# A change to a kernel

A Trainium2 kernel in raw Bass. Each change is traced through the code before it is run; then its result is given, and at the end why.

## The inputs

From the reference program:

~~~python
kernel_name = 'mk_vit_tower_cls_d1_tok_img4096_r4_efc593'
~~~

The reference program's inputs, by name, type and shape:

~~~text
x: float32 [64, 128, 64, 2]
cls_tok: float32 [1, 1, 1024]
L0_tok_log_dt: float32 [128]
L0_tok_B: float32 [128, 64, 2]
L0_tok_inv_A_real: float32 [128, 64]
L0_tok_A_imag: float32 [128, 64]
L0_attn_w_down: float32 [128, 1024]
L0_attn_b_down: float32 [128]
L0_attn_w_up: float32 [1024, 128]
L0_attn_b_up: float32 [1024]
L0_attn_gate1: float32 []
L0_attn_hy_in_w: float32 [552, 128]
L0_attn_hy_conv_w: float32 [288, 1, 7]
L0_attn_hy_conv_b: float32 [288]
L0_attn_hy_dt_bias: float32 [4]
L0_attn_hy_A_log: float32 [4]
L0_attn_hy_D: float32 [4]
L0_attn_hy_fcD_w: float32 [4, 256]
L0_attn_hy_norm_w: float32 [256]
L0_attn_hy_out_w: float32 [128, 256]
L0_ffn_base_W: float32 [1024, 1024]
L0_ffn_base_b: float32 [1024]
L0_ffn_router_W: float32 [15, 1024]
L0_ffn_router_b: float32 [15]
L0_ffn_A: float32 [8, 16, 1024]
L0_ffn_B: float32 [8, 1024, 16]
L0_ffn_expert_map: int32 [15]
~~~

## The kernel

This version passes the check below. Parts that the changes do not touch are left out, as marked.

~~~python
from contextlib import ExitStack
import numpy as np
import concourse.bass as bass
from concourse import mybir
F32 = mybir.dt.float32
F32R = mybir.dt.float32r
I32 = mybir.dt.int32
ALU = mybir.AluOpType
ACT = mybir.ActivationFunctionType
AX = mybir.AxisListType
P = 128
PI = float(np.pi)
# ... lines 13 to 20 left out
    def after(self, eng, n, j=None):
# ... lines 22 to 25 left out
def build(nc, x, cls_tok, log_dt, tok_B, inv_A_real, A_imag, w_down, b_down, w_up, b_up, gate1, in_w,
          conv_w, conv_b, dt_bias, A_log, hy_D, fcD_w, norm_w, out_w, base_W, base_b, router_W, router_b,
          lora_A, lora_B, expert_map, out, pairs=64):
    CS, NHT, NST, _ = x.shape
    DM, HID = w_down.shape
    KC = HID // P
    DIN = out_w.shape[1]
    NH = A_log.shape[0]
    HD = DIN // NH
    DST = (conv_w.shape[0] - DIN) // 2
    TAPS = conv_w.shape[2]
    NE, RK, _ = lora_A.shape
# ... lines 38 to 44 left out
    TILES = pairs + 1
    CLS = pairs
    with ExitStack() as keep:
        def sb(name, shape, dt=F32, ctx=None):
            return (ctx or keep).enter_context(nc.sbuf_tensor(name, shape, dt))
        def sem(name):
            return keep.enter_context(nc.semaphore(name))
# ... lines 52 to 55 left out
        Dbc = lone[:, 10:14]
# ... lines 57 to 76 left out
        w_hi = sb("w_hi", [P, KC, FW], F32R)
        w_lo = sb("w_lo", [P, KC, FW], F32R)
        wdT = sb("wdT", [P, KC, DM])
        wu_hi = sb("wu_hi", [P, HID], F32R)
        wu_lo = sb("wu_lo", [P, HID], F32R)
        lb_hi = sb("lb_hi", [P, HID], F32R)
        lb_lo = sb("lb_lo", [P, HID], F32R)
# ... lines 84 to 92 stand in the diff
        m_gt = sb("m_gt", [P, CS])
        up_sel = sb("up_sel", [P, P], F32R)
        base_sel = sb("base_sel", [P, P], F32R)
        biases = sb("biases", [P, HID], F32R)
        rbias = sb("rbias", [P, NR])
        onehot = sb("onehot", [P, NE, NR])
# ... lines 99 to 101 left out
        TP, TJR, TSR = slice(0, 16), slice(16, 32), slice(32, 35)
        TQ, TJI, TSI = slice(35, 51), slice(51, 67), slice(67, 70)
# ... lines 104 to 113 left out
        with ExitStack() as early:
            stage = [sb(f"stage{k}", [P, HID], F32, early)[:, :] for k in range(4)]
        XHI = sb("XHI", [P, 2, KC, P], F32R)
        XLO = sb("XLO", [P, 2, KC, P], F32R)
        HCH = 16
        CHUNKS = NHT // HCH
# ... lines 120 to 126 left out
        s_kept, s_near, s_turn, s_sin, s_exp, s_vals, s_tab = (sem(n) for n in ("s_kept", "s_near", "s_turn", "s_sin", "s_exp", "s_vals", "s_tab"))
        s_wt, s_hi, s_lo = sem("s_wt"), sem("s_hi"), sem("s_lo")
        banks = [keep.enter_context(nc.psum_tensor(f"bank{i}", [P, 512], F32)) for i in range(5)]
        bXYZ = keep.enter_context(nc.psum_tensor("bXYZ", [P, 1536], F32))
        banks += [bXYZ[:, 512 * k:512 * (k + 1)] for k in range(3)]
        stage += [HB[:, k, :] for k in range(2)]
        NS = len(stage)
        pieces = [("d", 0), ("b", 0)] + [("w", o) for o in range(4)] + [("u", 0)] + [("w", o) for o in range(4, KC)] + \
                 [("A", 0), ("r", 0)]
        s_ld = [sem(f"s_ld{i}") for i in range(NS)]
        loaded, count = [], [0] * NS
        for n, (kind, _) in enumerate(pieces):
            count[n % NS] += 16 * (NE if kind == "b" else 1)
            loaded.append(count[n % NS])
        def weight_job(n, g):
# ... lines 142 to 150 left out
            hi, lo = (wu_hi, wu_lo) if kind == "u" else (lb_hi, lb_lo)
            hi, lo = (w[:, 512 * g:512 * g + 512].rearrange("p (a b) -> p a b", a=4) for w in (hi, lo))
# ... lines 153 to 157 left out
        def load(eng, n):
# ... lines 159 to 163 left out
            eng.dma_start(dst, dram[kind](o)).then_inc(s_ld[n % NS], 16)
        def angles(dve, c):
            hs = slice(c * HCH, (c + 1) * HCH)
            every = [P, HCH, NL]
            dve.tensor_tensor(frac[:, :, :], lsp[:, :].unsqueeze(1).broadcast_to(every),
                              omt[:, hs].unsqueeze(2).broadcast_to(every), ALU.mult).then_inc(s_near, 1)
            dve.wait_ge(s_near, 2 * c + 1)
            dve.tensor_scalar(fall[:, :, :], frac[:, :, :], ROUND, None, ALU.add).then_inc(s_near, 1)
            dve.wait_ge(s_near, 2 * c + 2)
            dve.scalar_tensor_tensor(frac[:, :, :], fall[:, :, :], ROUND, frac[:, :, :], ALU.subtract,
                                     ALU.subtract).then_inc(s_turn, 1)
            dve.wait_ge(s_turn, 2 * c + 1)
            dve.tensor_tensor(fall[:, :, :], lst[:, :].unsqueeze(1).broadcast_to(every),
                              sig[:, hs].unsqueeze(2).broadcast_to(every), ALU.mult).then_inc(s_turn, 1)
        def waves(act, c):
            act.wait_ge(s_turn, 2 * c + 1)
            if c:
                act.wait_ge(s_kept, 16 * c)
            act.activation(tab[:, :, NL:2 * NL], frac[:, :, :], ACT.Sin, scale=-TURN).then_inc(s_sin, 1)
            act.wait_ge(s_sin, 3 * c + 1)
            act.activation(frac[:, :, :], frac[:, :, :], ACT.Abs).then_inc(s_sin, 1)
            act.wait_ge(s_sin, 3 * c + 2)
            act.activation(tab[:, :, 0:NL], frac[:, :, :], ACT.Sin, scale=-TURN, bias=half_pi[:, 0:1]).then_inc(s_sin, 1)
        def falls(act, c):
            act.wait_ge(s_turn, 2 * c + 2)
            act.activation(fall[:, :, :], fall[:, :, :], ACT.Exp).then_inc(s_exp, 1)
        def values(dve, c):
            dve.wait_ge(s_sin, 3 * c + 3)
            dve.wait_ge(s_exp, c + 1)
            both = tab[:, :, :].rearrange("p h (r n) -> p h r n", r=2)
            dve.tensor_tensor(both, both, fall[:, :, :].unsqueeze(2).broadcast_to([P, HCH, 2, NL]), ALU.mult).then_inc(s_vals, 1)
        def products(pool, c):
            hs = slice(c * HCH, (c + 1) * HCH)
            al, be = (t[:, hs].unsqueeze(2).broadcast_to([P, HCH, 16]) for t in (alp, bet))
            Vr, Vi = tab[:, :, TP], tab[:, :, TQ]
            ib, ia, rb = frac[:, :, 0:16], frac[:, :, 16:32], fall[:, :, 0:16]
            TT = pool.tensor_tensor
            pool.wait_ge(s_vals, c + 1)
            TT(ib, Vi, be, ALU.mult).then_inc(s_tab, 1)
            TT(ia, Vi, al, ALU.mult).then_inc(s_tab, 1)
            TT(rb, Vr, be, ALU.mult).then_inc(s_tab, 1)
            pool.wait_ge(s_tab, 6 * c + 3)
            TT(Vr, Vr, al, ALU.mult).then_inc(s_tab, 1)
            pool.wait_ge(s_tab, 6 * c + 4)
            TT(Vr, Vr, ib, ALU.add).then_inc(s_tab, 1)
            TT(Vi, rb, ia, ALU.subtract).then_inc(s_tab, 1)
        def keep_tables(sp, c):
            sp.wait_ge(s_tab, 6 * c + 6)
            sp.dma_start(tables[c * HCH // 2:(c + 1) * HCH // 2].rearrange("t f b k -> f t b k"),
                         tab[:, :, :].rearrange("f (t b) k -> f t b k", b=2)).then_inc(s_kept, 16)
        with ExitStack() as tmp:
# ... lines 215 to 219 left out
            fc_s = ts("fc_s", [NH, DIN])
# ... lines 221 to 228 left out
            bias_s = ts("bias_s", [P, HID])
# ... lines 230 to 245 left out
            def tsem(name):
                return tmp.enter_context(nc.semaphore(name))
# ... lines 248 to 251 left out
            s_bias, s_sel = tsem("s_bias"), tsem("s_sel")
            s_dup, s_par, s_tdt, s_exps = tsem("s_dup"), tsem("s_par"), tsem("s_tdt"), tsem("s_exps")
            s_sg, s_om, s_trig = tsem("s_sg"), tsem("s_om"), tsem("s_trig")
            s_albe, s_chain, s_first_wt, s_first_hi = tsem("s_albe"), tsem("s_chain"), tsem("s_first_wt"), tsem("s_first_hi")
            jobs = [([inw_s[:, 2, :], inw_s[:, 3, :]], P, wx[:, :].rearrange("p (a b) -> p a b", a=2), None, 1.0, -1),
# ... lines 257 to 269 stand in the diff
            def _(sp):
                def small(dst, src):
                    sp.dma_start(dst, src).then_inc(s_small, 16)
                sp.dma_start(ldt[:, :], log_dt.unsqueeze(0).broadcast_to([P, NHT])).then_inc(s_first, 16)
# ... lines 274 to 285 left out
                small(nw[:, 1:2], norm_w[P:DIN].unsqueeze(1))
# ... lines 287 to 290 left out
                small(bias_s[UP_ROWS, :], b_up.unsqueeze(0).broadcast_to([64, HID]))
                small(bias_s[BASE_ROWS, :], base_b.unsqueeze(0).broadcast_to([64, HID]))
                small(rbias[:, :], router_b.unsqueeze(0).broadcast_to([P, NR]))
                small(emap[:, :], expert_map.unsqueeze(0).broadcast_to([P, NR]))
                small(dtb[:, :], dt_bias.unsqueeze(0).broadcast_to([P, NH]))
                small(alog[:, :], A_log.unsqueeze(0).broadcast_to([P, NH]))
# ... lines 297 to 312 stand in the diff
                keep_tables(sp, 0)
            @block.gpsimd
            def _(pool):
# ... lines 316 to 320 left out
                for t in (ident, earlier0, later0):
                    pool.memset(t[:, :], 0.0).then_inc(s_pool, 1)
                pool.wait_ge(s_pool, 4)
                pool.affine_select(out=ident[:, :], in_=ident[:, :], compare_op=ALU.not_equal, fill=1.0,
# ... lines 325 to 343 left out
                for k, (sel, row) in enumerate(((up_sel, 0), (up_sel, 32), (base_sel, 64), (base_sel, 96))):
# ... lines 345 to 351 left out
                def link(ins):
                    links[0] += 1
                    ins.then_inc(s_chain, 1)
                    pool.wait_ge(s_chain, links[0])
# ... lines 356 to 371 stand in the diff
                pe.wait_ge(s_dup, 4)
                for k in range(4):
                    ins = pe.transpose(banks[7][:, k * P:(k + 1) * P], dup[:, k, :, :].rearrange("p a b -> p (a b)"),
                                       ident[:, :])
                ins.then_inc(s_par, 1)
                pe.wait_ge(s_small, 16 * NSMALL)
                for k, (src, m, _, lo, _, n) in enumerate(jobs):
                    if n >= 0:
                        pe.wait_ge(s_ld[n % NS], loaded[n])
                    if k >= RING:
                        pe.wait_ge(s_first_hi, k - RING + 1)
# ... lines 383 to 386 left out
            def _(act):
# ... lines 388 to 408 left out
                act.activation(biases[:, :], bias_s[:, :], ACT.Copy).then_inc(s_bias, 1)
                for k, (src, m, dst, lo, scale, n) in enumerate(jobs):
                    act.wait_ge(s_first_wt, k + 1)
                    cols = banks[k % RING][:, 0:len(src) * m].rearrange("p (a b) -> p a b", b=m)
                    act.activation(dst, cols, ACT.Copy, scale=scale).then_inc(s_first_hi, 1)
            @block.vector
            def _(dve):
                cnt = [0]
                def link(ins):
                    cnt[0] += 1
                    ins.then_inc(s_dve, 1)
                    dve.wait_ge(s_dve, cnt[0])
# ... lines 421 to 433 left out
                for k, src in enumerate((ai_s[:, :], ar_s[:, :], b_s[:, :, 0], b_s[:, :, 1])):
                    dve.tensor_copy(dup[:, k, :, :], src.unsqueeze(2).broadcast_to([P, NST, 2])).then_inc(s_dup, 1)
# ... lines 436 to 504 left out
                put("g4", TT(V["t3"], V["al"], V["t0"], ALU.mult))
                after("g2")
                put("Gr", TT(V["Gr"], V["Gr"], V["Gi"], ALU.subtract))
                after("g4")
# ... lines 509 to 512 left out
                after("al0", "Gi")
                put("al", STT(V["al"], V["t1"], odcm2[:, 0:1], V["al"], ALU.mult, ALU.add))
                after("be0")
# ... lines 516 to 521 stand in the diff
                link(dve.reciprocal(al1[:, :], gate[:, :]))
                link(TS(be1[:, :], al1[:, :], -1.0, 1.0, ALU.mult, ALU.add))
                link(TS(al1[:, :], al1[:, :], 1.0, None, ALU.add))
# ... lines 525 to 528 left out
        XHT = sb("XHT", [P, KC, P])
# ... lines 530 to 536 left out
        CX = sb("CX", [P, 2, 4, CS])
        CB = sb("CB", [P, 2, CS])
        XS = sb("XS", [P, 2 * 4 * CS])
        BT = sb("BT", [DST, 4 * CS])
        CT = sb("CT", [DST, 4 * CS])
# ... lines 542 to 557 left out
        DD = sb("DD", [P, 2 * NH])
# ... lines 559 to 563 left out
        PW = sb("PW", [P, NE, NR])
        WE = sb("WE", [P, NE])
        HW = sb("HW", [P, P])
        bO = banks[0:3]
        bR = banks[2]
        SPLIT = (0, C1, C2, HID)
        RH, RL = HC, HC + P
        HT = slice(HC + FW - HID, HC + FW - HID + P)
# ... lines 572 to 585 stand in the diff
        S = {}
        for n, c in per.items():
            c, unit = c if isinstance(c, tuple) else (c, 1)
# ... lines 589 to 593 left out
        def wait_carry(eng, t, p):
            if not (isinstance(t, int) and t < 0):
# ... lines 596 to 599 left out
        def inc(ins, name):
            ins.then_inc(S[name].sem, S[name].unit)
        def wait(eng, n, **at):
            for name, j in at.items():
                S[name].after(eng, n, j)
        def apart(eng):
            eng.nop(nofuse=True)
        def active(i, lag, count):
            return (not isinstance(i, int)) or 0 <= i - lag < count
        def v3(ap, b):
            return ap.rearrange("p (a b) -> p a b", b=b)
        def decays(d, part):
            return AS[:, part, d, :, :].bitcast(F32).rearrange("p a h -> p (a h)").unsqueeze(2) \
# ... lines 613 to 628 stand in the diff
            with nc.Fori(LOOP_FROM, LOOP_TO, 2, engines=[eng.engine], hint_back_edge=eng in (nc.vector, nc.scalar)) as m:
                for u in range(2):
# ... lines 631 to 633 left out
        with nc.Block() as block:
            @block.sync
            def _(sp):
# ... lines 637 to 643 stand in the diff
                        wait_carry(sp, i - 2, p)
                        sp.dma_start(T[:, p, :], cls_tok[0].broadcast_to([P, HID])).then_inc(S["cls_in"].sem, 16)
# ... lines 646 to 656 left out
                    if active(i, 0, TILES):
# ... lines 658 to 660 left out
                        sp.dma_start(dst[:, HID:HID + P], U[:, p, 0, :]).then_inc(carry[p], 16)
                        wait(sp, i, tt=1)
# ... lines 663 to 673 stand in the diff
                def at(dram, t):
                    return dram[t] if isinstance(t, int) else dram[bass.ds(t, 1)].rearrange("a f k -> (a f) k")
                def load_x(t, p):
                    wait(sp, t - 2, xt=1, xswap=1, v1=1, wr=1, v2=1, wi=2)
                    apart(sp)
                    if isinstance(t, int) and t <= CHUNKS:
                        sp.wait_ge(s_kept, 16 * (2 * t // HCH + 1))
                    tb = tables[t] if isinstance(t, int) else tables[bass.ds(t, 1)].rearrange("a f b k -> (a f) b k")
# ... lines 682 to 687 left out
                def store(t, p):
# ... lines 689 to 693 left out
                    for b in range(2):
                        row = t * 2 + b + 1
                        dst = out[:, row, :] if isinstance(t, int) else out[:, bass.ds(row, 1), :].rearrange("c a d -> c (a d)")
# ... lines 697 to 701 left out
            def _(pool):
                def body(i, p):
                    A, A1, D = active(i, 0, CLS), active(i, 0, TILES), active(i, 4, TILES)
                    H, G = active(i, 1, TILES + 2), active(i, 2, TILES + 2)
# ... lines 706 to 712 stand in the diff
                            wait(pool, i - 1, xt=1)
                            apart(pool)
                            xi = XI[:, p, :].rearrange("p (n r) -> p n r", r=2)
                            inc(pool.tensor_copy(XSW[:, :, :], xi[:, :, ::-1]), "xswap")
                    def kernel_q():
                        if A:
                            wait_x(pool, i, p)
                            wait(pool, i - 1, vsum=1)
                            inc(pool.tensor_tensor(V2[:, :, :, :], TB[:, p, :, TQ].unsqueeze(2).broadcast_to([P, 2, 16, 16]),
                                                   TB[:, p, :, TJI].unsqueeze(3).broadcast_to([P, 2, 16, 16]), ALU.mult), "v2")
# ... lines 723 to 734 left out
                    def gram_back():
                        if G:
                            wait(pool, r, g4=2)
                            wait(pool, r - 1, ns=1)
                            dtB = SP16["dt"][:, 1, :, :].unsqueeze(3).broadcast_to([P, 2, NH, CS])
                            inc(pool.tensor_tensor(NB[:, :, :].rearrange("p (a h) t -> p a h t", a=2),
# ... lines 741 to 747 stand in the diff
                    def root_y():
                        if G:
# ... lines 750 to 773 left out
                    def decays_back(part):
                        if H:
                            wait(pool, q, asp=2)
                            wait(pool, r, seg=1)
# ... lines 778 to 807 left out
            def _(act):
                def copy(dst, src, name, scale=1.0):
                    inc(act.activation(dst, src, ACT.Copy, scale=scale), name)
                def body(i, p):
                    A, A1 = active(i, 0, CLS), active(i, 0, TILES)
                    D, E = active(i, 4, TILES), active(i, 5, TILES)
                    H, G = active(i, 1, TILES + 2), active(i, 2, TILES + 2)
# ... lines 815 to 833 stand in the diff
                            wait(act, q, pin=1 if c < 2 else 3)
                            wait(act, q - 1, trx=1, gram=1)
                            if c < 2:
                                src = bX[:, :].rearrange("p (c g t) -> p c g t", c=2, g=4)[:, c]
                                inc(act.activation(CX[:, c], src, ACT.Identity, bias=cb[:, c:c + 1],
                                                   scale=cw[:, c, TAPS - 1:TAPS]), "conv0")
                            else:
                                src = bY[:, 0:2 * CS].rearrange("p (g t) -> p g t", g=2)
# ... lines 842 to 871 left out
                    def gated_hi():
                        if D:
                            wait(act, td, gt=1)
                            wait(act, td - 1, up=2)
                            copy(GTS[:, 0, :], GT[:, :], "gth")
                    def keep_x():
                        if A:
                            wait(act, i, xt=1)
                            wait(act, i - 1, wr=1, wi=2)
                            copy(XTC[:, :, :, :].rearrange("p a b c -> p (a b c)"), bK[:, 0:256], "xtc")
                    def keep_xs():
# ... lines 883 to 889 stand in the diff
                            inc(act.activation(EX[:, :, :].rearrange("p a b -> p (a b)"), bZ[:, :], ACT.Exp), "ex")
                    def keep_h(b, h):
                        if A:
# ... lines 893 to 895 left out
                            copy(T[CS * b:CS * (b + 1), p, HALF * h:HALF * (h + 1)], bK[CS * h:CS * (h + 1), :], "hev")
# ... lines 897 to 901 left out
                    def squares(a):
                        if G:
                            wait(act, r, yz=1)
                            wait(act, r - 1, ms=1)
                            if a:
                                wait(act, r, sq=1)
                            inc(act.activation(SQ[:, :], v3(XD[:, :, :].rearrange("p a b -> p (a b)"), 256)[:, a, :],
                                               ACT.Square, accum_out=SSQ[:, a:a + 1]), "sq")
                    def keep_y():
                        if G:
                            wait(act, r, tyn=1, mm=1)
# ... lines 913 to 919 left out
                    def exp_dt():
                        if H:
                            wait(act, q, dtc=2)
                            inc(act.activation(SP16["u"][:, :, :, :], SP16["a"][:, :, :, :], ACT.Exp), "edt")
                    def silu_z():
                        if H:
                            wait(act, q, pin=3, dtc=1)
                            wait(act, r, yz=1)
# ... lines 928 to 933 left out
                    def silu_x():
                        if H:
                            wait(act, q, conv=NCONV)
                            cx = CX[:, :, :, :].rearrange("p a b c -> p (a b c)")
                            inc(act.activation(cx, cx, ACT.Silu), "xs")
                    def silu_bc(k):
                        if H:
                            wait(act, q, cbc=TAPS - 1)
                            wait(act, r, gram=1)
# ... lines 943 to 945 left out
                    def split_hi(g):
                        if D:
                            wait(act, td, tr2=g + 1)
                            wait(act, td - 2, o=3)
                            copy(XHI[:, p, 4 * g:4 * g + 4, :], v3(bT[:, :], P), "xhi")
# ... lines 951 to 956 left out
                    weight_hi(0)
                    weight_hi(1)
                    weight_hi(2)
# ... lines 960 to 965 stand in the diff
                    keep_h(0, 0)
                    keep_h(0, 1)
# ... lines 968 to 1005 left out
            def _(dve):
                TT, TS, STT = dve.tensor_tensor, dve.tensor_scalar, dve.scalar_tensor_tensor
                def body(i, p):
                    A, A1 = active(i, 0, CLS), active(i, 0, TILES)
                    D, E = active(i, 4, TILES), active(i, 5, TILES)
                    H, G = active(i, 1, TILES + 2), active(i, 2, TILES + 2)
                    q, r, td, te = i - 1, i - 2, i - 4, i - 5
# ... lines 1013 to 1029 stand in the diff
                            if s == 1:
                                wait(dve, q, conv0=2)
                            else:
                                wait(dve, q, conv=2 * (s - 2) + c + 1)
                            src = bX[:, :].rearrange("p (c g t) -> p c g t", c=2, g=4)[:, c]
                            k = TAPS - 1 - s
                            inc(STT(CX[:, c, :, s:CS], src[:, :, 0:CS - s], cw[:, c, k:k + 1], CX[:, c, :, s:CS],
                                    ALU.mult, ALU.add), "conv")
                    def softplus(j):
# ... lines 1039 to 1041 left out
                        if j > 0:
                            wait(dve, q, dtc=j)
                        if j == 0:
                            wait(dve, q, conv0=4)
                            wait(dve, q - 1, nb=1)
# ... lines 1047 to 1066 left out
                        elif j == 11:
                            wait(dve, q - 1, nb=1)
# ... lines 1069 to 1083 left out
                    def shift_real():
                        if A:
                            wait(dve, i, xtc=1)
                            wait(dve, i - 1, km=2)
                            inc(TT(W[:, :, 1:4, :], XTC[:, 0, :, :].unsqueeze(2).broadcast_to([P, 2, 3, CS]),
                                   TB[:, p, :, TSR].unsqueeze(3).broadcast_to([P, 2, 3, CS]), ALU.mult), "wr")
                    def shift_sum():
                        if A:
                            wait(dve, i, wi=1, wr=1)
# ... lines 1093 to 1101 stand in the diff
                            else:
                                ins = TT(GB[:, :, 0:CS - 1], gr[:, :, 1:CS],
                                         m_gt[:, 0:CS - 1].unsqueeze(1).broadcast_to([P, 2, CS - 1]), ALU.mult)
# ... lines 1105 to 1114 stand in the diff
                            wait(dve, r - 1, outp=1, mm=1)
                            dtF = SP16["dt"][:, 0, :, :].unsqueeze(3).broadcast_to([P, 2, NH, CS])
                            inc(TT(NF[:, :, :].rearrange("p (a h) t -> p a h t", a=2),
                                   GF[:, :, :].unsqueeze(2).broadcast_to([P, 2, NH, CS]), dtF, ALU.mult), "nf")
                    def gram_sum():
                        if G:
                            wait(dve, r, nf=1, nb=1)
                            inc(TT(NF[:, :, :], NF[:, :, :], NB[:, :, :], ALU.add), "ns")
                    def mix_matrix():
                        if G:
                            wait(dve, r, ns=1, ex=1)
                            wait(dve, r - 1, yy=1)
                            inc(TT(Mt[:, :, :], NF[:, :, :], EX[:, :, :], ALU.mult), "mm")
                    def add_skip():
                        if G:
                            wait(dve, r, yy=1, xd=1)
                            inc(TT(xd, bX[:, :], xd, ALU.add), "y1")
                    def times_z():
                        if G:
                            wait(dve, r, y1=1, sz=1)
                            inc(TT(xd, xd, SZ[:, :], ALU.mult), "yz")
                    def mean_square():
                        if G:
                            wait(dve, r, sq=2)
# ... lines 1139 to 1247 left out
                    def decays_forth(part):
                        if H:
                            wait(dve, q, asp=part + 1)
                            wait(dve, r, seg=1)
                            inc(TT(RF[:, part, :, :], m_lt[:, :].unsqueeze(1).broadcast_to([P, 2 * NH, CS]),
                                   decays(0, part), ALU.mult), "rf")
                    def split_decays(part):
                        if H:
                            if part == 0:
                                wait(dve, q, dtc=NDT)
                                wait(dve, r, rb=2, rf=2)
# ... lines 1259 to 1262 left out
                    def final(h):
                        if E:
# ... lines 1265 to 1267 left out
                            c = slice(SPLIT[h], SPLIT[h + 1])
                            inc(TT(HB[:, 1 - p, c], bO[h][:, 0:SPLIT[h + 1] - SPLIT[h]], HB[:, 1 - p, c], ALU.add), "fin")
                    def add_base():
                        if E:
                            wait(dve, te, rt=1)
                            inc(TT(HB[:, 1 - p, C2:HID], bR[:, 0:HC], HB[:, 1 - p, C2:HID], ALU.add), "fin")
                    weight_lo(0)
                    weight_lo(1)
                    weight_lo(2)
# ... lines 1277 to 1282 stand in the diff
                    gram_forth()
                    gram_sum()
                    mix_matrix()
# ... lines 1286 to 1357 left out
            def _(pe):
                mm, tr = pe.matmul, pe.transpose
                def body(i, p):
                    A, A1 = active(i, 0, CLS), active(i, 0, TILES)
                    D, E = active(i, 4, TILES), active(i, 5, TILES)
# ... lines 1363 to 1378 stand in the diff
                            pe.wait_ge(s_lo, JOBS)
                    def ffn(c0, c1, bank, ks):
                        for k in ks:
                            for n, (xs_, ws) in enumerate(((XHI, w_hi), (XHI, w_lo), (XLO, w_hi))):
                                ins = mm(bank[:, 0:c1 - c0], xs_[:, 1 - p, k, :], ws[:, k, c0:c1],
                                         start=(c0 == C2 and k == 0 and n == 0), stop=(c0 == C2 and k == KC - 1 and n == 2))
# ... lines 1385 to 1449 left out
                    def bT_free(user):
                        if user == TURN_D:
                            wait(pe, min(i, CLS) if isinstance(i, int) else i, xte=2)
# ... lines 1453 to 1457 left out
                        else:
                            wait(pe, td - 1, xlo=2)
                            wait(pe, min(i - 1, CLS) if isinstance(i, int) else i - 1, xte=2)
# ... lines 1461 to 1487 left out
                    def project_x():
                        if H:
                            u_ready()
                            wait(pe, r, y1=1)
# ... lines 1492 to 1494 left out
                    def project_bc():
                        if H:
                            wait(pe, min(q, TILES - 1) if isinstance(i, int) else q, gelu=1)
# ... lines 1498 to 1502 left out
                    def project_z():
                        if H:
                            wait(pe, min(q, TILES - 1) if isinstance(i, int) else q, gelu=1)
                            wait(pe, r, yte=1, u2=1)
                            wait(pe, td, gt=1)
                            for a in range(2):
                                ins = mm(zd[:, a, :], U[:, 1 - p, a, :], wz[:, :], start=True, stop=True)
                            inc(ins, "pin")
                    def u_ready():
                        wait(pe, min(q, TILES - 1) if isinstance(i, int) else q, gelu=1)
# ... lines 1513 to 1536 stand in the diff
                        if G:
                            wait(pe, r, rf=2, rb=2, sz=1)
                            for a in range(2):
                                for n, (m, dec) in enumerate(((earlier, RF), (earlier, RF), (later, RB), (later, RB))):
                                    ins = mm(bZ[:, 256 * a:256 * (a + 1)], m[:, :],
                                             dec[:, n % 2, NH * a:NH * (a + 1), :].rearrange("p h t -> p (h t)"),
                                             start=(n == 0), stop=(n == 3))
# ... lines 1544 to 1550 stand in the diff
                                    rows = slice(CS * b, CS * (b + 1))
                                    ins = mm(bX[rows, HD * k:HD * (k + 1)], Mt[rows, k, :], XS[rows, HD * k:HD * (k + 1)],
                                             start=True, stop=True)
                            inc(ins, "yy")
                    def turn_y():
                        if G:
                            wait(pe, r, yn=2, ex=1)
                            for c in range(2):
                                for a in range(2):
                                    ins = tr(bZ[:, (2 * c + a) * P:(2 * c + a + 1) * P],
                                             XD[:, NH * a + 2 * c:NH * a + 2 * c + 2, :].rearrange("p a b -> p (a b)"),
                                             ident[:, :])
# ... lines 1563 to 1569 stand in the diff
                            inc(ins, "outp")
                    weights_made()
                    weight_turn(0)
                    weight_turn(1)
                    weight_turn(2)
# ... lines 1575 to 1625 stand in the diff
                iterations(pe, body)
_INS = ["x", "cls_tok", "L0_tok_log_dt", "L0_tok_B", "L0_tok_inv_A_real", "L0_tok_A_imag", "L0_attn_w_down",
# ... lines 1628 to 1631 left out
def kernel(**inputs):
# ... lines 1633 to 1642 left out
    steps, rows, states, _ = inputs["x"].shape
# ... lines 1644 to 1648 left out
~~~

## The check

Each version is built for the chip and then run in the instruction-level simulator with its race detector on. The run must end, and the outputs must be finite and agree with the reference within bounds. A version can fail by a data race, a semaphore race, a deadlock, NaN or inf, wrong values, a read of memory that it has not written, or a refusal by the build. The simulator fills memory that was never written with NaN and refuses most reads of bytes that still belong to an earlier tile. The race detector takes semaphore waits and drains, with what follows from them, as order. Queue order serves between TensorE's matmuls and transposes, except in the row-tile case below; on another engine it does not order a compute instruction's write after an earlier compute instruction's read, whatever the distance. It also counts as data races, when nothing orders them, two engines on one PSUM bank and 32-partition quadrant, reads included; two matmuls from different row tiles of one tiling mode into one bank and quadrant; and two Pool instructions in which different Q7 cores both read or both write the same 16 partitions, the cores being counted from each operand's start partition. A wait on an engine's compute instruction covers its earlier compute instructions. Most reads of SBUF or PSUM bytes last written under another tensor's name are refused, padding included.

## Change 1, to the kernel above

~~~diff
--- before.py
+++ after.py
@@ -84,9 +84,9 @@
         wx = sb("wx", [P, DIN])
         wbc = sb("wbc", [P, BCP])
         wz = sb("wz", [P, DIN + 2 * NH])
-        fcT = sb("fcT", [P, 2, NH])
         owT = sb("owT", [P, 2, DM])
-        ident = sb("ident", [P, P])
+        idfc = sb("idfc", [P, P + 2 * NH])
+        ident = idfc[:, NH:NH + P]
         earlier = sb("earlier", [P, P], F32R)
         later = sb("later", [P, P], F32R)
         m_lt = sb("m_lt", [P, CS])
@@ -257,13 +257,14 @@
                     ([inw_s[:, 0, :], inw_s[:, 1, :]], P, wz[:, 0:DIN].rearrange("p (a b) -> p a b", a=2), None, 1.0, -1),
                     ([bc_s[0:BCP, :]], BCP, wbc[:, 0:BCP].unsqueeze(1), None, 1.0, -1),
                     ([dt_s[:, :]], 2 * NH, wz[:, DIN:DIN + 2 * NH].unsqueeze(1), None, 1.0, -1),
-                    ([fc_s[:, 0:P], fc_s[:, P:DIN]], NH, fcT[:, :, :], None, 1.0, -1),
+                    ([fc_s[:, 0:P]], NH, idfc[:, 0:NH].unsqueeze(1), None, 1.0, -1),
+                    ([fc_s[:, P:DIN]], NH, idfc[:, NH + P:P + 2 * NH].unsqueeze(1), None, 1.0, -1),
                     ([ow_s[:, 0:P]], P, owT[:, 0:1, :], None, nw[:, 0:1], -1),
                     ([ow_s[:, P:DIN]], P, owT[:, 1:2, :], None, nw[:, 1:2], -1)]
             for g in range(2):
                 src, m, dst, _ = weight_job(0, g)
                 jobs.append((src, m, dst, None, 1.0, 0))
-            RING, SMALL_JOBS = 4, 7
+            RING, SMALL_JOBS = 4, 8
             NSMALL = 29
             block = tmp.enter_context(nc.Block())
             @block.sync
@@ -297,16 +298,16 @@
                 small(Dbc[:, :], hy_D.unsqueeze(0).broadcast_to([P, NH]))
                 small(bdn[:, :], b_down.unsqueeze(1))
                 small(gate[:, :], gate1.broadcast_to([P, 1]))
-                n = pieces.index(("b", 0))
-                st4 = stage[n].rearrange("p (a e r) -> p a e r", a=KC, e=NE)
-                for e in range(NE):
-                    sp.dma_start(st4[:, :, e, :], lora_B[e].rearrange("(a p) r -> p a r", p=P)).then_inc(s_ld[n], 16)
                 sp.wait_ge(s_zero, 3)
                 for k in range(2):
                     small(bc_s[32 * k:32 * k + DST, :], in_w[2 * DIN + DST * k:2 * DIN + DST * (k + 1), :])
                     for r0 in (32 * k, 64 + 32 * k):
                         small(cwb[r0:r0 + DST, :], cwr[DIN + DST * k:DIN + DST * (k + 1), :])
                         small(cbb[r0:r0 + DST, :], conv_b[DIN + DST * k:DIN + DST * (k + 1)].unsqueeze(1))
+                n = pieces.index(("b", 0))
+                st4 = stage[n].rearrange("p (a e r) -> p a e r", a=KC, e=NE)
+                for e in range(NE):
+                    sp.dma_start(st4[:, :, e, :], lora_B[e].rearrange("(a p) r -> p a r", p=P)).then_inc(s_ld[n], 16)
                 sp.wait_ge(s_tab, 6)
                 for t in range(2):
                     sp.dma_start(TB[:, t, :, :], tab[:, 2 * t:2 * t + 2, :]).then_inc(x_in[t], 16)
@@ -356,16 +357,13 @@
                 TT = pool.tensor_tensor
                 pool.memset(w_hi[:, :, FW - 1:FW].bitcast(F32), 0.0)
                 pool.memset(w_lo[:, :, FW - 1:FW].bitcast(F32), 0.0)
-                pool.wait_ge(s_albe, 1)
-                products(pool, 0)
                 pool.wait_ge(s_small, 16 * NSMALL)
                 link(pool.tensor_copy(emf[:, :], emap[:, :]))
                 for e in range(NE):
                     pool.tensor_scalar(onehot[:, e, :], emf[:, :], float(e), None, ALU.is_equal).then_inc(s_onehot, 1)
                 pool.wait_ge(s_onehot, NE)
-                pool.wait_ge(s_bias, 1)
-                for lo in (slice(32, 64), slice(96, P)):
-                    link(TT(biases[lo, :], bias_s[lo, :], biases[lo, :].bitcast(F32), ALU.subtract))
+                pool.wait_ge(s_albe, 1)
+                products(pool, 0)
             @block.tensor
             def _(pe):
                 pe.wait_ge(s_masks, 1)
@@ -516,6 +514,9 @@
                 STT(V["be"], V["t1"], evc2m[:, 0:1], V["be"], ALU.mult, ALU.add).then_inc(s_albe, 1)
                 after("al")
                 values(dve, 0)
+                dve.wait_ge(s_bias, 1)
+                for lo in (slice(32, 64), slice(96, P)):
+                    TT(biases[lo, :], bias_s[lo, :], biases[lo, :].bitcast(F32), ALU.subtract)
                 dve.wait_ge(s_exps, 3)
                 link(TS(negA[:, :], alog[:, :], -1.0, None, ALU.mult))
                 link(TS(gate[:, :], gt0[:, :], 1.0, None, ALU.add))
@@ -572,14 +573,15 @@
         bK = banks[3]
         bT = banks[4]
         bX, bY, bZ = banks[5], banks[6], banks[7]
-        FC0 = 2 * CS
+        G0, QW = 264, P + NH
+        xf = bXYZ[:, 512 - 2 * QW:512 + 2 * QW].rearrange("p (a k) -> p a k", a=2)
         ZW, Z0 = DIN + 2 * NH, 512 - CS * 4 - 2 * NH
         zd = bXYZ[:, 512 + Z0:512 + Z0 + 2 * ZW].rearrange("p (a k) -> p a k", k=ZW)
         NCONV, NDT, NSM = 2 * (TAPS - 1), 13, 8
         per = dict(cls_in=(1, 16), xswap=1, xt=1, xtc=1, wr=1, wi=2, wsum=1, v1=1, v2=1, vsum=1,
                    km=2, hev=4, st1=4, rs1=1, sd1=1, nm1=1, xh1=1, tt=1, tr1=2, xte=2, down=1, gelu=1,
                    pin=3, xms=1, conv0=4, conv=NCONV, cbm=TAPS - 1, cbc=TAPS - 1, dtc=NDT, asp=2, edt=1, xs=5, sz=1, trx=1, gram=1, xse=1,
-                   rf=2, rb=2, seg=1, ex=1, g4=2, dd=1, nf=1, nb=1, ns=1, mm=1, xd=1, yy=1, y1=1, yz=1, sq=2,
+                   rf=2, rb=2, seg=1, ex=1, g4=2, dd=2, nf=1, nb=1, ns=1, mm=1, xd=1, yy=1, y1=1, yz=1, sq=2,
                    ms=1, rs=1, yn=2, tyn=1, yte=1, outp=1, u2=1, gt=1, gth=1, gtl=1,
                    fetched=(2, 16), up=2, h1=2, st2=4, rs2=1, nm2=1, xh2=1, tr2=2, xhi=2, xlo=2,
                    rt=1, sm=NSM, se=1, hw=1, trh=1, hwe=1, hwl=1, o=3, fin=4)
@@ -613,16 +615,17 @@
                 .broadcast_to([P, 2 * NH, CS])
         LOOP_FROM, LOOP_TO, LAST = 8, CLS - 2, TILES + 5
         assert CLS % 2 == 0 and LOOP_TO > LOOP_FROM
-        JOBS, PER_I, JOBS_END = 2 * (len(pieces) - 1), 6, 4
-        RING3 = (bO[0], bO[1], bR)
-        assert JOBS == PER_I * JOBS_END
+        JOBS, JOBS_FROM = 2 * (len(pieces) - 1), (0, 4, 10, 17, 24)
+        JOBS_END, LOADS = len(JOBS_FROM) - 1, ((6, 9), (9, 12), (12, 13))
+        RING2 = (bO[0], bR)
+        assert JOBS == JOBS_FROM[-1]
         def job_at(i, j):
-            if isinstance(i, int) and i < JOBS_END:
-                k = PER_I * i + j
+            if isinstance(i, int) and i < JOBS_END and j < JOBS_FROM[i + 1] - JOBS_FROM[i]:
+                k = JOBS_FROM[i] + j
                 return (k,) + weight_job(1 + k // 2, k % 2)
             return None
         def chunk_at(i):
-            return i if isinstance(i, int) and 1 <= i < CHUNKS else None
+            return i + 1 if isinstance(i, int) and i < CHUNKS - 1 else None
         def iterations(eng, body):
             for i in range(LOOP_FROM):
                 body(i, i % 2)
@@ -637,7 +640,7 @@
                 def body(i, p):
                     if active(i, -1, CLS + 1) and not (isinstance(i, int) and not 1 < i + 1 < CLS):
                         load_x(i + 1, 1 - p)
-                    if isinstance(i, int) and i < 2:
+                    if isinstance(i, int) and i < len(LOADS):
                         load_weights(i)
                     if isinstance(i, int) and i == CLS:
                         wait(sp, i - 2, xh1=1)
@@ -663,11 +666,11 @@
                         apart(sp)
                         sp.dma_start(dst[:, 0:HID], T[:, p, :]).then_inc(carry[p], 16)
                     if chunk_at(i):
-                        keep_tables(sp, i)
-                    if isinstance(i, int) and i == CHUNKS - 1:
+                        keep_tables(sp, chunk_at(i))
+                    if isinstance(i, int) and i == CHUNKS - 2:
                         sp.wait_ge(s_kept, 16 * CHUNKS)
                 def load_weights(i):
-                    for n in range(NS + 4 * i, min(NS + 4 * i + 4, len(pieces))):
+                    for n in range(*LOADS[i]):
                         if n > NS:
                             sp.wait_ge(s_wt, 2 * (n - NS))
                         load(sp, n)
@@ -706,7 +709,7 @@
                     q, r, td = i - 1, i - 2, i - 4
                     def table_products():
                         if chunk_at(i):
-                            products(pool, i)
+                            products(pool, chunk_at(i))
                     def swap():
                         if A:
                             wait_x(pool, i, p)
@@ -741,7 +744,7 @@
                                                    GB[:, :, :].unsqueeze(2).broadcast_to([P, 2, NH, CS]), dtB, ALU.mult), "nb")
                     def skip():
                         if G:
-                            wait(pool, r, xse=1, dd=1)
+                            wait(pool, r, xse=1, dd=2)
                             wait(pool, r - 1, yn=2, tyn=1)
                             inc(pool.tensor_tensor(XD[:, :, :], v3(XS[:, :], HD),
                                                    DD[:, :].unsqueeze(2).broadcast_to([P, 2 * NH, HD]), ALU.mult), "xd")
@@ -815,19 +818,19 @@
                     q, r, td, te = i - 1, i - 2, i - 4, i - 5
                     def table_waves():
                         if chunk_at(i):
-                            if i == 1:
+                            if i == 0:
                                 for k in range(2):
                                     act.wait_ge(x_in[k], 48)
-                            waves(act, i)
+                            waves(act, chunk_at(i))
                     def table_falls():
                         if chunk_at(i):
-                            falls(act, i)
+                            falls(act, chunk_at(i))
                     def weight_hi(j):
                         job = job_at(i, j)
                         if job:
                             k, src, m, hi, lo = job
                             act.wait_ge(s_wt, k + 1)
-                            cols = RING3[k % 3][:, 0:4 * m].rearrange("p (a b) -> p a b", b=m)
+                            cols = RING2[k % 2][:, 0:4 * m].rearrange("p (a b) -> p a b", b=m)
                             act.activation(hi, cols, ACT.Copy).then_inc(s_hi, 1)
                     def conv_first(c):
                         if H:
@@ -883,7 +886,7 @@
                         if G:
                             wait(act, r, trx=1)
                             wait(act, r - 1, xd=1)
-                            copy(XS[:, :], bX[:, :], "xse")
+                            copy(v3(XS[:, :], DIN), xf[:, :, NH:NH + DIN], "xse")
                     def exp_decays():
                         if G:
                             wait(act, r, seg=1)
@@ -960,6 +963,7 @@
                     weight_hi(3)
                     weight_hi(4)
                     weight_hi(5)
+                    weight_hi(6)
                     keep_x()
                     exp_decays()
                     keep_xs()
@@ -1013,17 +1017,17 @@
                     xd = XD[:, :, :].rearrange("p a b -> p (a b)")
                     def table_angles():
                         if chunk_at(i):
-                            dve.wait_ge(s_tab, 6 * i)
-                            angles(dve, i)
+                            dve.wait_ge(s_tab, 6 * chunk_at(i))
+                            angles(dve, chunk_at(i))
                     def table_values():
                         if chunk_at(i):
-                            values(dve, i)
+                            values(dve, chunk_at(i))
                     def weight_lo(j):
                         job = job_at(i, j)
                         if job:
                             k, src, m, hi, lo = job
                             dve.wait_ge(s_hi, k + 1)
-                            cols = RING3[k % 3][:, 0:4 * m].rearrange("p (a b) -> p a b", b=m)
+                            cols = RING2[k % 2][:, 0:4 * m].rearrange("p (a b) -> p a b", b=m)
                             TT(lo, cols, hi.bitcast(F32), ALU.subtract).then_inc(s_lo, 1)
                     def conv(s, c):
                         if H:
@@ -1093,9 +1097,9 @@
                             inc(TT(W[:, :, 1:4, :], W[:, :, 1:4, :], WI[:, :, :, :], ALU.add), "wsum")
                     def gram(d):
                         if G:
-                            wait(dve, r, gram=1)
+                            wait(dve, r, gram=1, xse=1)
                             wait(dve, r - 1, nb=1, nf=1)
-                            gr = bY[:, 0:2 * CS].rearrange("p (a c) -> p a c", a=2)
+                            gr = bY[:, G0:G0 + 2 * CS].rearrange("p (a c) -> p a c", a=2)
                             if d == 0:
                                 ins = TT(GF[:, :, 1:CS], gr[:, :, 0:CS - 1],
                                          m_lt[:, 1:CS].unsqueeze(1).broadcast_to([P, 2, CS - 1]), ALU.mult)
@@ -1105,10 +1109,11 @@
                             inc(ins, "g4")
                     def skip_scale():
                         if G:
-                            wait(dve, r, gram=1)
+                            wait(dve, r, xse=1)
                             wait(dve, r - 1, xd=1)
-                            inc(TT(DD[:, :].rearrange("p (a h) -> p a h", a=2), v3(bY[:, FC0:FC0 + 2 * NH], NH),
-                                   Dbc[:, :].unsqueeze(1).broadcast_to([P, 2, NH]), ALU.add), "dd")
+                            inc(TT(v3(DD[:, :], NH), xf[:, :, 0:NH], Dbc[:, :].unsqueeze(1).broadcast_to([P, 2, NH]), ALU.add), "dd")
+                            wait(dve, r, dd=1)
+                            inc(TT(v3(DD[:, :], NH), xf[:, :, NH + DIN:2 * QW], v3(DD[:, :], NH), ALU.add), "dd")
                     def gram_forth():
                         if G:
                             wait(dve, r, g4=2)
@@ -1277,6 +1282,7 @@
                     weight_lo(3)
                     weight_lo(4)
                     weight_lo(5)
+                    weight_lo(6)
                     gram(0)
                     gram(1)
                     kernel_p()
@@ -1363,16 +1369,20 @@
                     H, G = active(i, 1, TILES + 2), active(i, 2, TILES + 2)
                     q, r, td, te = i - 1, i - 2, i - 4, i - 5
                     u = U[:, 1 - p, :, :].rearrange("p a t -> p (a t)")
+                    def warm(n):
+                        if isinstance(i, int) and i <= JOBS_END:
+                            for _ in range(4):
+                                mm(bO[1][:, :], up_sel[:, :], biases[:, 0:512], start=True, stop=True)
                     def weight_turn(j):
                         job = job_at(i, j)
                         if job:
                             k, src, m, hi, lo = job
                             n = 1 + k // 2
                             pe.wait_ge(s_ld[n % NS], loaded[n])
-                            if k >= 3:
-                                pe.wait_ge(s_lo, k - 2)
+                            if k >= 2:
+                                pe.wait_ge(s_lo, k - 1)
                             for c, a in enumerate(src):
-                                ins = tr(RING3[k % 3][:, c * m:(c + 1) * m], a, ident[0:m, 0:m])
+                                ins = tr(RING2[k % 2][:, c * m:(c + 1) * m], a, ident[0:m, 0:m])
                             ins.then_inc(s_wt, 1)
                     def weights_made():
                         if isinstance(i, int) and i == JOBS_END:
@@ -1513,24 +1523,19 @@
                         wait(pe, r - 1, u2=1)
                     def turn_xs():
                         if G:
-                            wait(pe, r, xs=1, conv=NCONV)
-                            for a in range(2):
-                                for c in range(2):
-                                    ins = tr(bX[:, (2 * a + c) * P:(2 * a + c + 1) * P],
-                                             CX[:, c, 2 * a:2 * a + 2, :].rearrange("p g t -> p (g t)"), ident[:, :])
-                            inc(ins, "trx")
-                    def grams():
-                        if G:
                             wait(pe, r, dtc=1, xs=5, conv=NCONV, sz=1)
                             for a in range(2):
                                 for c in range(2):
-                                    mm(bY[:, FC0 + NH * a:FC0 + NH * (a + 1)],
-                                       CX[:, c, 2 * a:2 * a + 2, :].rearrange("p g t -> p (g t)"),
-                                       fcT[:, c, :], start=(c == 0), stop=(c == 1))
+                                    ins = mm(xf[:, a, QW * c:QW * (c + 1)], CX[:, c, 2 * a:2 * a + 2, :].rearrange("p g t -> p (g t)"),
+                                             idfc[:, NH * c:NH * c + QW], start=True, stop=True)
+                            inc(ins, "trx")
+                    def grams():
+                        if G:
+                            wait(pe, r, dtc=1, xs=5, conv=NCONV, sz=1)
                             for a in range(2):
                                 for b in range(2):
                                     c = slice(P * a + CS * b, P * a + CS * (b + 1))
-                                    ins = mm(bY[CS * b:CS * (b + 1), CS * a:CS * (a + 1)], BT[:, c], CT[:, c],
+                                    ins = mm(bY[CS * b:CS * (b + 1), G0 + CS * a:G0 + CS * (a + 1)], BT[:, c], CT[:, c],
                                              start=True, stop=True)
                             inc(ins, "gram")
                     def decay_sums():
@@ -1544,7 +1549,7 @@
                             inc(ins, "seg")
                     def mix():
                         if G:
-                            wait(pe, r, mm=1, xse=1)
+                            wait(pe, r, mm=1, xse=1, dd=2)
                             apart(pe)
                             for k in range(2 * NH):
                                 for b in range(2):
@@ -1563,7 +1568,7 @@
                             inc(ins, "tyn")
                     def project_out():
                         if G:
-                            wait(pe, r, yte=1, g4=2, dd=1)
+                            wait(pe, r, yte=1, g4=2, dd=2)
                             yt = YT[:, :, :].rearrange("p a b -> p (a b)")
                             for c in range(2):
                                 ins = mm(bY[:, 0:256], owT[:, c, :], yt[:, 256 * c:256 * (c + 1)], start=(c == 0), stop=(c == 1))
@@ -1575,51 +1580,64 @@
                     weight_turn(3)
                     weight_turn(4)
                     weight_turn(5)
+                    weight_turn(6)
                     grams()
+                    warm(0)
                     decay_sums()
                     turn_xs()
                     turn_x()
                     bases(0, 0, 1)
+                    warm(1)
                     route(0, 1)
                     route(2, 3)
                     bases(1, 0, 1)
                     route(3, 4)
+                    warm(2)
                     route(6, 7)
                     mix()
                     route(5, 6)
                     s4d(0)
+                    warm(3)
                     route(1, 2)
                     bases(0, 1, 2)
                     project_x()
                     route(4, 5)
+                    warm(4)
                     route(7, 8)
                     s4d(1)
                     bases(0, 3, 4)
                     turn_y()
+                    warm(5)
                     bases(0, 4, 5)
                     bases(0, 2, 3)
                     project_out()
                     bases(0, 7, 8)
+                    warm(6)
                     bases(1, 1, 2)
                     project_z()
                     project_bc()
                     up(0)
+                    warm(7)
                     up(1)
                     bases(1, 4, 5)
                     bases(1, 5, 6)
                     turn_a(0)
+                    warm(8)
                     bases(1, 2, 3)
                     bases(0, 5, 6)
                     bases(0, 6, 7)
                     turn_a(1)
+                    warm(9)
                     turn_h()
                     bases(1, 7, 8)
                     bases(1, 3, 4)
                     bases(1, 6, 7)
+                    warm(10)
                     lora(0)
                     lora(1)
                     lora(2)
                     turn_d(0)
+                    warm(11)
                     down()
                     turn_d(1)
                 UP, TURN_A, TURN_D = range(3)
~~~

### Trace

1. Hunks in order.
 - `fcT` and `ident` merge into `idfc` [P, P+2·NH]; `ident` is a column view.
 - The fc setup job splits in two; `SMALL_JOBS` goes 7 to 8.
 - The lora_B DMAs into `stage[1]` move after the zero-padded small loads.
 - Pool setup: `products(pool, 0)` moves last; the `biases` subtraction moves to Vector.
 - `xf` is a view over bX/bY, grams move to `G0 = 264`, `dd` counts 2.
 - The weight ring shrinks to two banks, with new `JOBS_FROM` and `LOADS`.
 - Table chunks run one iteration earlier, on SP, Pool, ACT and DVE.
 - `turn_xs` becomes four matmuls against `idfc`; `grams` loses its fc part.
 - `mix`, `skip` and `project_out` wait for `dd=2`; `gram` and `skip_scale` wait for `xse`.
 - `warm` adds matmuls into `bO[1]`; `grams` runs before `turn_xs`.

2. Sizes. XS copied whole from a 512-column bank, `v3(SQ source, 256)` and the 64-row grams give CS=64, NH=4, HD=64, DIN=256. `JOBS == JOBS_FROM[-1]` = 24 needs 13 pieces, so KC=8 and HID=1024. NS = 4+2 = 6. With pairs=64 and two table rows per pair, NHT=128 and CHUNKS=8. The SBUF sum is unchanged: 8+128 words became 136.

3. `idfc` columns: 0:4 fc of channels 0..127, 4:132 identity, 132:136 fc of channels 128..255. Who writes them? The two new jobs transpose `fc_s[:, 0:P]` and `fc_s[:, P:DIN]` with `ident[0:4, 0:4]`, and ACT copies [P,1,4] into 0:4 and 132:136. Pool writes the identity, disjoint bytes. The row pitch of 136 floats changes only the step of dim 0. All 136 columns exist before the main block.

4. Setup ring: ten jobs now. Jobs 8 and 9 land in banks 0 and 1. PE waits `s_first_hi >= k-3`, so reuse is ordered for copied jobs. Jobs 8 and 9 are last, so no later transpose reuses their banks in setup.

5. Can the reordered setup block? SP issues every `small` before `sp.wait_ge(s_tab, 6)`, so Pool's wait for `16 * NSMALL` does not need `s_tab`. Pool then does onehot, waits `s_albe` and `s_vals`, and reaches `s_tab` = 6. DVE now waits `s_bias` after `values(dve, 0)`. ACT gives it at the `biases` copy, before its job loop. ACT lines 388 to 408 are left out; the printed DVE lines after this wait feed only `biases`, `negA`, `gate`, `al1` and `be1`. No printed line closes a cycle.

6. The moved subtraction: `TT(biases[lo, :], bias_s[lo, :], biases[lo, :].bitcast(F32), ALU.subtract)`, with no increment. Both inputs and the output start in the same quadrant (32 or 96), and the two instructions touch disjoint partitions. Is it ordered before PE reads? The next `link(TS(negA...))` is waited on by DVE itself, so that wait covers the earlier subtractions for DVE. PE reads `biases` only in the main block, after the setup block has ended.

7. `xf`: QW=132, columns 248..775 of `bXYZ`. Part a=0 is bX 248..511; a=1 is bY 0..263. Each matmul of 132 columns stays in one bank. For c=0 the rhs is `idfc[0:132]`, giving fc then channels 0..127. For c=1 it is `idfc[4:136]`, giving channels 128..255 then fc. So 4:260 is the transposed x, contiguous, and 0:4 plus 260:264 are the fc partial sums. `v3(XS, DIN)` keeps the old order (2a+c)·128. `DD` becomes fc0 + D, then + fc1: the old value.

8. `start=True` on all four matmuls clears bits of the whole bank, gram's region included. The Trainium skill's PSUM page says bits are cleared, not data, and nothing accumulates across them. Gram data in bY 264..391 stays intact, disjoint from 0..263.

9. Earlier contents. `zd` covers bY 248..511 and bZ 0..263. `grams` and `turn_xs` both wait `dtc=1, xs=5, conv=NCONV, sz=1` for tile r, so z, dt and conv readers are finished. `decay_sums` still follows `grams` and inherits the dtc wait.

10. Bank collisions on bX and bY. ACT `keep_xs` reads both after `trx`, which is now the last PE write in program order of grams/turn_xs. DVE `gram` waits `gram=1, xse=1` and `skip_scale` waits `xse=1`, so DVE follows ACT. The next bX write, `mix`, waits `xse=1, dd=2`. The next bY write is `project_out`, with `g4=2, dd=2`. `warm` touches bank 1 only. In `skip_scale` the second add is in place on `DD` and waits `dd=1`. Each DVE add has one PSUM input; the two-bank span resembles `zd`, which also crosses a boundary. Closed.

11. Does `gram` waiting for `xse` at the front of DVE's body make a loop? ACT reaches `keep_xs` after `keep_x` (needs `xt`) and `exp_decays` (needs `seg`). Both come from PE before `mix`, and their printed DVE inputs are last iteration's. `mix` now needs dd, which `skip_scale` gives. Its call line is left out, but it must already precede `add_skip`, since `xd` needs dd. No printed wait puts it behind `yy`.

12. Weight ring. Iterations take k = 0..3, 4..9, 10..16, 17..23, at most 7, matching calls 0..6. PE job k waits `s_lo >= k-1`, meaning job k-2 is fully consumed from the same bank. ACT and DVE use `RING2[k % 2]` and serialize through `s_hi`. PE writes the other bank meanwhile.

13. Loads. i=0: n=6,7,8 wait at most `s_wt` 4; PE reaches 4 in i=0. i=1: n=9,10,11 wait 6,8,10; PE reaches 10. i=2: n=12 waits 12; PE reaches 17. Jobs of i=2 need n=6..9, loaded by i=1; i=3 needs n=9..12, loaded by i=2. `load_x` comes before these waits on SP, so x is not held back. HB slots (n=10, 11) are last read by k=18..21 in i=3, before `weights_made` at i=4.

14. Tables. i=0 runs chunk 1, i=6 chunk 7. DVE waits `s_tab` 6 before refilling `frac`. ACT at i=0 waits `x_in` 48 and `s_kept` 16 before overwriting `tab`, so the TB copies and the stored chunk 0 are safe. At i=1 `waves(2)` needs 32, given by SP at i=0. SP at i=6 waits 128, and `load_x(8)` at i=7 needs 32. The last int-gated load is t=8. Closed.

15. `warm`: up to i=4, F32R `up_sel` and `biases[:, 0:512]`, both fully written, into 512 columns of bank 1. At i ≤ 4 `final` (E, i ≥ 5) does not read it, and the ring no longer uses it. The output matmuls read `XHI` filled at td, hence from i=5. The start of `bO[1]`'s group is in lines left out; the printed `ffn` starts only C2's bank, so an opening `start` there was already required over stale sums.

16. No fault found. The riskiest new access is the two-bank ACT read of `xf` beside DVE's reads of bY, closed by `wait(dve, r, gram=1, xse=1)` and `wait(pe, r, mm=1, xse=1, dd=2)`. Residual doubt lies in unseen call positions and unseen setup waits. The forecast is a pass.

Verdict before the run: it passes the check (chance of passing: 86 in 100).

### Result

The version passed the check.

## Why change 1 passed

A near version failed with a data race:

~~~text
RaceCondition: Single-core race (core 0)
READ(DD) without proper synchronization with prior op WRITE(DD) which is DVE instruction #156, but this READ is only synchronized with DVE instructions through #155.
Prior Instruction I-4106 : DVE TensorTensor wait:S[dd]>=1 out=[dt.float32@DD_set:[[8, 128], [1, 8]]] in=[dt.float32@bXYZ_set+508:[[1536, 128], [264, 2], [1, 4]], dt.float32@DD_set:[[8, 128], [1, 8]]] op=AluOpType.add  update:S[dd]++1
Current Instruction I-1014 :  PL TensorTensor wait:S[dd]>=1 out=[dt.float32@XD_set:[[512, 128], [1, 512]]] in=[dt.float32@XS_set:[[512, 128], [1, 512]], dt.float32@DD_set:[[8, 128], [1, 8], [0, 64]]] op=AluOpType.mult  update:S[xd]++1
~~~

From that version to this one:

~~~diff
--- before.py
+++ after.py
@@ -745,5 +745,5 @@
                     def skip():
                         if G:
-                            wait(pool, r, xse=1, dd=1)
+                            wait(pool, r, xse=1, dd=2)
                             wait(pool, r - 1, yn=2, tyn=1)
                             inc(pool.tensor_tensor(XD[:, :, :], v3(XS[:, :], HD),
~~~

The change splits the skip scale into two Vector adds. The first writes `DD` from `xf[:, :, 0:NH]` plus `Dbc`. The second adds `xf[:, :, NH + DIN:2 * QW]` in place. Each carries `inc(..., "dd")`, and `per` now has `dd=2`. `DD` is final only at the second increment. Pool reads it in `skip`, so the easiest break is an old count left there; `wait(pool, r, xse=1, dd=2)` keeps it right.

The near version kept `dd=1` in that line. Its message names the pair: DVE I-4106, reading `bXYZ_set+508` (248 + 260, the second fc part) and updating `S[dd]`, against Pool I-1014, reading `DD` after `S[dd]>=1`. The read was ordered only through DVE #155, while the write is #156. The rule is in the message; the Trainium skill's architecture page agrees that engines run in parallel and synchronize only through semaphores. On a chip the Pool multiply could take `DD` without the second half's contribution (not run).

The PSUM side holds through `wait(dve, r, gram=1, xse=1)`, `wait(dve, r, xse=1)`, and the waits of `mix` for `xse=1, dd=2` and `project_out` for `g4=2, dd=2`.

The trace in hindsight. The forecast was right. Steps 7 and 10 carried it: the column layout and the bank order of bX and bY. The Pool read of `DD`, where the near version broke, was never tested as a risk.

Step 13 is false where it says "so x is not held back": at i=0 no `load_x` is issued, and `load_x(2)` at i=1 stands behind the i=0 waits for `s_wt` 2 and 4. PE reaches 4 in i=0, so this is harmless.

The pass settles the doubts of steps 5 and 11 about a cycle, and of step 15 about an opening `start` in bank 1. Those steps rested on left-out lines.

To carry over. When one producer step becomes two increments on the same semaphore, the second updating the buffer in place, check that every reader on another engine waits for the full new count, not only the PSUM users.
